# A change to a kernel

A Trainium2 kernel in Tile for eight cores. Each change is traced through the code before it is run; then its result is given, and at the end why.

## The inputs

From the reference program:

~~~python
kernel_name = 'mk_decoder_postln_d1_seqx_r4_4fc5f6'
~~~

The reference program's inputs, by name, type and shape, before any split over the cores:

~~~text
x: bfloat16 [2, 512, 1024]
ctx_4096: bfloat16 [2, 1024, 1024]
L0_attn_wq: bfloat16 [4096, 1024]
L0_attn_wk: bfloat16 [1024, 1024]
L0_attn_wv: bfloat16 [1024, 1024]
L0_attn_wo: bfloat16 [1024, 4096]
L0_xattn_x1_scale: bfloat16 [1]
L0_xattn_x1_zp: bfloat16 [1]
L0_xattn_x2_scale: bfloat16 [1]
L0_xattn_x2_zp: bfloat16 [1]
L0_ffn_w_gate: bfloat16 [2752, 1024]
L0_ffn_w_up: bfloat16 [2752, 1024]
L0_ffn_w_down: bfloat16 [1024, 2752]
~~~

## The kernel

This version passes the check below.

~~~python
import concourse.bass as bass
from concourse import mybir
from concourse.masks import make_identity
BF = mybir.dt.bfloat16
F32 = mybir.dt.float32
I32 = mybir.dt.int32
ALU = mybir.AluOpType
ACTF = mybir.ActivationFunctionType
AX = mybir.AxisListType
ENG = mybir.EngineType
G8 = [list(range(8))]
MAGIC = 12582912.0
ALL = ("core_a", "core_b", "hbm")
def input_shard_spec():
    return {
        "ctx_4096": ("core_a", None, None),
        "L0_attn_wq": (ALL, None),
        "L0_attn_wk": (ALL, None),
        "L0_attn_wv": (ALL, None),
        "L0_attn_wo": (None, ALL),
        "L0_ffn_w_gate": (ALL, None),
        "L0_ffn_w_up": (ALL, None),
        "L0_ffn_w_down": (None, ALL),
    }
def kernel(tc, ins, outs):
    nc = tc.nc
    x, ctx, out = ins["x"], ins["ctx_4096"], outs[0]
    wq, wk, wv, wo = (ins["L0_attn_" + n] for n in ("wq", "wk", "wv", "wo"))
    wg, wu, wd = (ins["L0_ffn_w_" + n] for n in ("gate", "up", "down"))
    sb = tc.sbuf_pool(name="sb", bufs=1)
    wk2 = tc.sbuf_pool(name="wk2", bufs=2)
    psS = tc.psum_pool(name="psS", bufs=2)
    psM = tc.psum_pool(name="psM", bufs=3)
    psT = tc.psum_pool(name="psT", bufs=1)
    man = tc.manual_schedule(engines={ENG.PE, ENG.DVE, ENG.Activation, ENG.SP, ENG.Pool})
    with sb as sb, wk2 as wp, psS as psS, psM as psM, psT as psT, man:
        xT = [sb.tile([128, 8, 512], BF, name=f"xT{h}", tag=f"xT{h}") for h in range(2)]
        wqT = sb.tile([128, 8, 512], BF, name="wqT")
        wkT = sb.tile([128, 8, 128], BF, name="wkT")
        wvT = sb.tile([128, 8, 128], BF, name="wvT")
        woT = sb.tile([128, 4, 1024], BF, name="woT")
        wgT = sb.tile([128, 8, 352], BF, name="wgT")
        wuT = sb.tile([128, 8, 352], BF, name="wuT")
        tailT = sb.tile([128, 2, 8, 16], BF, name="tailT")
        wdT = sb.tile([128, 3, 1024], BF, name="wdT")
        KT = sb.tile([128, 2, 512], BF, name="KT")
        V = sb.tile([128, 2, 4, 128], BF, name="V")
        cr = sb.tile([128, 8, 1024], BF, name="cr", tag="big0")
        cq = sb.tile([128, 8, 1024], BF, name="cq", tag="big1")
        xo = [sb.tile([128, 512], BF, name=f"xo{h}") for h in range(2)]
        QT = [sb.tile([128, 4, 512], BF, name=f"QT{h}") for h in range(2)]
        OT = [sb.tile([128, 4, 512], BF, name=f"OT{h}") for h in range(2)]
        red = [[sb.tile([128, 512], BF, name=f"red{i}{h}") for h in range(2)] for i in range(2)]
        part = [sb.tile([128, 4, 1024], BF, name=f"part{h}") for h in range(2)]
        x2f = [sb.tile([128, 512], F32, name=f"x2f{h}") for h in range(2)]
        allx = [None, None]
        ident = sb.tile([128, 128], BF, name="ident")
        make_identity(nc, ident[:])
        mask = sb.tile([128, 256], BF, name="mask")
        nc.gpsimd.memset(mask[:], 0.0)
        nc.gpsimd.affine_select(out=mask[:], in_=mask[:], compare_op=ALU.is_ge, fill=-1e30,
                                base=128, pattern=[[-1, 256]], channel_multiplier=1)
        nc.gpsimd.affine_select(out=mask[:], in_=mask[:], compare_op=ALU.is_ge, fill=-1e30,
                                base=-1, pattern=[[1, 256]], channel_multiplier=-1)
        mhalf = sb.tile([128, 1], F32, name="mhalf")
        nc.gpsimd.memset(mhalf[:], -0.5)
        fold = sb.tile([128, 128], F32, name="fold")
        nc.gpsimd.memset(fold[:], 0.0)
        for base in (0, 64, -64):
            nc.gpsimd.affine_select(out=fold[:], in_=fold[:], compare_op=ALU.not_equal, fill=0.5,
                                    base=base, pattern=[[-1, 128]], channel_multiplier=1)
        def tx(dst, src):
            nc.sync.dma_start_transpose(out=dst, in_=src)
        def tx_x(h, b):
            tx(xT[h][:, :, b * 256:(b + 1) * 256], x[b, h * 256:(h + 1) * 256, :])
        tx(wkT[:], wk[:, :])
        tx_x(0, 0)
        tx_x(0, 1)
        tx(wvT[:], wv[:, :])
        for g in range(4):
            tx(wqT[:, :, g * 128:(g + 1) * 128], wq[g * 128:(g + 1) * 128, :])
        tx_x(1, 0)
        tx_x(1, 1)
        scb = sb.tile([128, 4], BF, name="scb")
        sc = sb.tile([128, 8], F32, name="sc")
        for j, n in enumerate(("x1_scale", "x1_zp", "x2_scale", "x2_zp")):
            nc.sync.dma_start(out=scb[:, j:j + 1], in_=ins["L0_xattn_" + n][:].partition_broadcast(128))
        for k in range(4):
            nc.sync.dma_start(out=cr[:, 2 * k:2 * k + 2, :], in_=ctx[0, k * 256:(k + 1) * 256, :].rearrange("(a p) d -> p a d", p=128))
        tx(woT[:], wo[:, :])
        pid = nc.sync.partition_id()
        xrows = x.rearrange("b t d -> (b t) d")
        for h in range(2):
            for c in range(2):
                nc.sync.dma_start(out=xo[h][c * 64:(c + 1) * 64, :],
                                  in_=xrows[bass.ds(pid * 64 + (pid // 4) * 256 + h * 256, 64), c * 512:(c + 1) * 512])
        for j, (d, s) in enumerate(((wgT, wg), (wuT, wu))):
            tx(d[:, :, 0:336], s[0:336, :])
            tx(tailT[:, j, :, :], s[328:344, :])
        tx(wdT[:, 0:2, :], wd[:, 0:256])
        tx(wdT[:, 2:3, :], wd[:, 216:344])
        def mm512():
            return psM.tile([128, 512], F32, name="mm")
        def ev(eng, dst, src):
            if eng == "a":
                nc.scalar.copy(out=dst, in_=src)
            else:
                nc.vector.tensor_copy(dst, src)
        def scalars():
            nc.vector.tensor_copy(sc[:, 0:4], scb[:])
            nc.vector.reciprocal(sc[:, 4:5], sc[:, 0:1])
            nc.vector.reciprocal(sc[:, 5:6], sc[:, 2:3])
            nc.vector.tensor_tensor(out=sc[:, 6:7], in0=sc[:, 0:1], in1=sc[:, 2:3], op=ALU.mult)
        def fq_ctx(k):
            v = wp.tile([128, 1024], mybir.dt.int16, name="fqv", bufs=3)
            nc.scalar.activation(out=v[:], in_=cr[:, k, :], func=ACTF.Relu, scale=sc[:, 5:6], bias=sc[:, 3:4])
            nc.vector.tensor_scalar(out=cq[:, k, :], in0=v[:], scalar1=255.0, scalar2=sc[:, 3:4], op0=ALU.min, op1=ALU.subtract)
        def kproj(h):
            ps = mm512()
            for k in range(8):
                nc.tensor.matmul(ps[:], wkT[:, k, :], xT[h][:, k, :], start=k == 0, stop=k == 7)
            ev("v", KT[:, :, h * 256:(h + 1) * 256], ps[:].rearrange("p (b t) -> p b t", b=2))
        def vproj(h):
            ps = mm512()
            for j in range(4):
                for k in range(8):
                    nc.tensor.matmul(ps[:, j * 128:(j + 1) * 128], xT[h][:, k, j * 128:(j + 1) * 128],
                                     wvT[:, k, :], start=k == 0, stop=k == 7)
            ev("v", V[:, :, 2 * h:2 * h + 2, :], ps[:].rearrange("p (b t n) -> p b t n", b=2, t=2))
        def qproj(h, g):
            ps = mm512()
            for k in range(8):
                nc.tensor.matmul(ps[:], wqT[:, k, g * 128:(g + 1) * 128], xT[h][:, k, :], start=k == 0, stop=k == 7)
            nc.scalar.mul(out=QT[h][:, g, :], in_=ps[:], mul=128.0 ** -0.5)
        class Unit:
            def __init__(self, h, b, qh):
                self.h, self.b = h, b
                self.qb = 2 * h + qh
                self.nb = 2 if self.qb > 0 else 1
                self.W = 128 * self.nb
                self.m0 = 256 - self.W
                self.q0 = b * 256 + qh * 128
            def s1(self):
                h, b, qb, W, m0, q0 = self.h, self.b, self.qb, self.W, self.m0, self.q0
                S = self.S = psS.tile([128, 4, 256], F32, name="S")
                for g2 in range(2):
                    nc.tensor.matmul(S[:, 2 * g2:2 * g2 + 2, m0:256], ident[:],
                                     mask[:, m0:256].unsqueeze(1).to_broadcast([128, 2, W]), start=True, stop=False, skip_group_check=True)
                for g in range(4):
                    nc.tensor.matmul(S[:, g, m0:256], QT[h][:, g, q0:q0 + 128], KT[:, b, qb * 128 + 128 - W:qb * 128 + 128],
                                     start=False, stop=True, skip_group_check=True)
            def s2a(self):
                S, m0 = self.S, self.m0
                nm = wp.tile([128, 4], F32, name="nm")
                nc.vector.tensor_reduce(out=nm[:], in_=S[:, :, m0:256], axis=AX.X, op=ALU.max, negate=True)
                P = self.P = wp.tile([128, 4, 256], BF, name="P")
                sm = self.sm = wp.tile([128, 4], F32, name="sm")
                for g in range(4):
                    nc.scalar.activation(out=P[:, g, m0:256], in_=S[:, g, m0:256], func=ACTF.Exp, bias=nm[:, g:g + 1],
                                         scale=1.0, accum_out=sm[:, g:g + 1])
            def s2b(self):
                P, m0 = self.P, self.m0
                rs = wp.tile([128, 4], F32, name="rs")
                nc.vector.reciprocal(rs[:], self.sm[:])
                for g in range(4):
                    nc.vector.tensor_scalar(out=P[:, g, m0:256], in0=P[:, g, m0:256], scalar1=rs[:, g:g + 1], scalar2=None, op0=ALU.mult)
            def s3(self, eng="a"):
                P, m0, nb = self.P, self.m0, self.nb
                PTp = psT.tile([128, 2, 4, 128], BF, name="pt")
                for n in range(nb):
                    for g in range(4):
                        nc.tensor.transpose(PTp[:, n, g, :], P[:, g, m0 + n * 128:m0 + (n + 1) * 128], ident[:])
                PT = self.PT = wp.tile([128, 2, 4, 128], BF, name="PTs")
                ev(eng, PT[:, 0:nb], PTp[:, 0:nb])
            def s4(self, eng="v"):
                h, b, qb, nb, q0 = self.h, self.b, self.qb, self.nb, self.q0
                po = mm512()
                for n in range(nb):
                    nc.tensor.matmul(po[:], V[:, b, qb - nb + 1 + n, :], self.PT[:, n, :, :].rearrange("p g q -> p (g q)"),
                                     start=n == 0, stop=n == nb - 1)
                ev(eng, OT[h][:, :, q0:q0 + 128], po[:].rearrange("p (g q) -> p g q", g=4))
        def tsel(ap, t):
            return ap.rearrange("p (j t) -> p j t", t=4)[:, :, t]
        def rs_piece(i, h, c):
            src = part[h][:, :, c * 512:(c + 1) * 512]
            dst = red[i][h][c * 64:(c + 1) * 64, :]
            with tc.collective(replica_groups=G8, shared_outs=[dst], shared_ins=[src], sems=1) as cc:
                (s,) = cc.sems
                inc = cc.remote_dma_broadcast_einops(dst, src, remote_sem=s,
                                                     reduce="R (S i) t d -> S (i t) d", op=ALU.add, sizes={"S": 8})
                cc.wait_inc(s, inc, acquire=[dst], acquire_for_writing=[src])
        def proj(h, lhs, rhsT, nk, c, t, eng):
            ps = mm512()
            for k in range(nk):
                nc.tensor.matmul(ps[:], tsel(lhs[:, k, :], t), rhsT[:, k, c * 512:(c + 1) * 512], start=k == 0, stop=k == nk - 1)
            ev(eng, part[h][:, t, c * 512:(c + 1) * 512], ps[:])
        def wo_t(h, c, t):
            proj(h, OT[h], woT, 4, c, t, "va"[t % 2])
        def ln(dst, y):
            st = wp.tile([128, 6], F32, name="st")
            nc.vector.bn_stats(st[:], y)
            mv = wp.tile([128, 2], F32, name="mv")
            nc.vector.bn_aggr(mv[:], st[:])
            fp = psT.tile([128, 2], F32, name="pt")
            nc.tensor.matmul(fp[:], fold[:], mv[:], start=True, stop=True)
            ms = wp.tile([128, 4], F32, name="ms")
            nc.vector.tensor_copy(ms[:, 0:2], fp[:])
            nc.vector.tensor_tensor(out=ms[:, 2:3], in0=mv[:, 0:1], in1=ms[:, 0:1], op=ALU.subtract)
            nc.vector.scalar_tensor_tensor(out=ms[:, 3:4], in0=ms[:, 2:3], scalar=ms[:, 2:3], in1=ms[:, 1:2], op0=ALU.mult, op1=ALU.add)
            nc.vector.tensor_scalar(out=ms[:, 3:4], in0=ms[:, 3:4], scalar1=1e-5, scalar2=None, op0=ALU.add)
            rstd = wp.tile([128, 1], F32, name="rstd")
            nc.gpsimd.tensor_tensor(out=rstd[:], in0=ms[:, 3:4], in1=mhalf[:], op=ALU.pow)
            nc.vector.tensor_scalar(out=dst, in0=y, scalar1=ms[:, 0:1], scalar2=rstd[:, 0:1], op0=ALU.subtract, op1=ALU.mult)
        def transp(src):
            tp = psT.tile([128, 4, 128], BF, name="pt")
            for k in range(4):
                nc.tensor.transpose(tp[:, k, :], src[:, k * 128:(k + 1) * 128], ident[:])
            return tp
        mids = [{}, {}]
        def mid1(h):
            y = wp.tile([128, 512], F32, name="y")
            nc.vector.tensor_tensor(out=y[:], in0=red[0][h][:], in1=xo[h][:], op=ALU.add)
            x1 = mids[h]["x1"] = wp.tile([128, 512], F32, name="x1")
            ln(x1[:], y[:])
            v = wp.tile([128, 512], F32, name="fqw")
            q1 = mids[h]["q1"] = wp.tile([128, 512], BF, name="q1")
            nc.vector.tensor_scalar(out=v[:], in0=x1[:], scalar1=sc[:, 4:5], scalar2=sc[:, 1:2], op0=ALU.mult, op1=ALU.add)
            nc.vector.tensor_scalar(out=v[:], in0=v[:], scalar1=0.0, scalar2=MAGIC, op0=ALU.max, op1=ALU.add)
            nc.vector.tensor_scalar(out=v[:], in0=v[:], scalar1=MAGIC + 255.0, scalar2=-MAGIC, op0=ALU.min, op1=ALU.add)
            nc.vector.tensor_scalar(out=q1[:], in0=v[:], scalar1=sc[:, 1:2], scalar2=None, op0=ALU.subtract)
        def mid2(h):
            tp = transp(mids[h]["q1"])
            q1T = wp.tile([128, 4, 128], BF, name="q1T")
            ev("a", q1T[:], tp[:])
            ps = mm512()
            for kk in range(8):
                for c in range(2):
                    nc.tensor.matmul(ps[c * 64:(c + 1) * 64, :], q1T[:, kk % 4, (kk // 4) * 64:(kk // 4) * 64 + 64],
                                     cq[:, kk, c * 512:(c + 1) * 512], start=kk == 0, stop=kk == 7,
                                     tile_position=(0, c * 64), skip_group_check=True)
            y2 = wp.tile([128, 512], F32, name="y")
            nc.vector.scalar_tensor_tensor(out=y2[:], in0=ps[:], scalar=sc[:, 6:7], in1=mids[h]["x1"][:], op0=ALU.mult, op1=ALU.add)
            ln(x2f[h][:], y2[:])
            x2b = wp.tile([128, 512], BF, name="x2b")
            nc.scalar.copy(out=x2b[:], in_=x2f[h][:])
            mids[h]["x2b"] = x2b
        def mid3(h):
            tp = transp(mids[h]["x2b"])
            x2T = wp.tile([128, 512], BF, name="x2T")
            ev("a", x2T[:], tp[:].rearrange("p k c -> p (k c)"))
            allx[h] = sb.tile([128, 8, 512], BF, name=f"allx{h}", tag=f"xT{h}")
            with tc.collective(replica_groups=G8, shared_outs=[allx[h][:]], sems=1) as cc:
                (s,) = cc.sems
                inc = cc.remote_dma_broadcast_einops(allx[h][:], x2T[:], remote_sem=s, repeat="R p f -> S p R f")
                cc.wait_inc(s, inc, acquire=[allx[h][:]])
        def trunc_clip(dst, v, scale):
            ab = wp.tile([128, 512], F32, name="ab")
            sg = wp.tile([128, 512], BF, name="sg")
            nc.scalar.activation(out=ab[:], in_=v, func=ACTF.Abs, scale=scale)
            nc.scalar.activation(out=sg[:], in_=v, func=ACTF.Sign)
            nc.vector.tensor_scalar(out=ab[:], in0=ab[:], scalar1=128.0, scalar2=256.0, op0=ALU.min, op1=ALU.add)
            abi = ab[:].bitcast(I32)
            nc.vector.tensor_scalar(out=abi, in0=abi, scalar1=-32768, scalar2=None, op0=ALU.bitwise_and)
            nc.vector.scalar_tensor_tensor(out=dst, in0=ab[:], scalar=-256.0, in1=sg[:], op0=ALU.add, op1=ALU.mult)
            nc.vector.tensor_scalar(out=dst, in0=dst, scalar1=127.0, scalar2=None, op0=ALU.min)
        I0 = (0, 128, 216)
        inter = [None, None]
        def gu(h, it):
            if it == 0:
                inter[h] = wp.tile([128, 3, 512], BF, name="inter")
            pg, pu = mm512(), mm512()
            for dst, w in ((pg, wgT), (pu, wuT)):
                for kk in range(8):
                    o = (kk % 4) * 128 + (kk // 4) * 64
                    nc.tensor.matmul(dst[:], w[:, kk, I0[it]:I0[it] + 128], allx[h][:, :, o:o + 64], start=kk == 0, stop=kk == 7)
            sil = wp.tile([128, 512], F32, name="sil")
            nc.scalar.activation(out=sil[:], in_=pg[:], func=ACTF.Silu, scale=1.0 / 128.0)
            v = wp.tile([128, 512], F32, name="vv")
            nc.vector.tensor_tensor(out=v[:], in0=sil[:], in1=pu[:], op=ALU.mult)
            trunc_clip(inter[h][:, it, :], v[:], 1.0)
        def down(h, c):
            for t in range(4):
                proj(h, inter[h], wdT, 3, c, t, "va"[t % 2])
            rs_piece(1, h, c)
        def fin(h):
            dq = wp.tile([128, 512], BF, name="dq")
            trunc_clip(dq[:], red[1][h][:], 128.0)
            y = wp.tile([128, 512], F32, name="y")
            nc.vector.tensor_tensor(out=y[:], in0=x2f[h][:], in1=dq[:], op=ALU.add)
            ob = wp.tile([128, 512], BF, name="ob")
            ln(ob[:], y[:])
            fo = sb.tile([128, 8, 512], BF, name=f"fo{h}", tag=f"big{h}")
            with tc.collective(replica_groups=G8, shared_outs=[fo[:]], sems=1) as cc:
                (s,) = cc.sems
                inc = cc.remote_dma_broadcast_einops(fo[:], ob[:], remote_sem=s, repeat="R p f -> S p R f")
                cc.wait_inc(s, inc, acquire=[fo[:]])
            for b in range(2):
                for c in range(2):
                    nc.sync.dma_start(
                        out=out[b, h * 256:(h + 1) * 256, c * 512:(c + 1) * 512].rearrange("(j t) d -> t j d", t=64),
                        in_=fo[c * 64:(c + 1) * 64, b * 4:(b + 1) * 4, :])
        U = [Unit(h, b, qh) for h in range(2) for b in range(2) for qh in range(2)]
        A, B = 0, 1
        kproj(A)
        vproj(A)
        for g in range(4):
            qproj(A, g)
        U[0].s1()
        U[0].s2a()
        kproj(B)
        U[1].s1()
        U[0].s2b()
        U[1].s2a()
        vproj(B)
        U[0].s3()
        U[1].s2b()
        U[0].s4()
        U[2].s1()
        U[2].s2a()
        qproj(B, 0)
        U[1].s3()
        U[2].s2b()
        U[1].s4()
        U[3].s1()
        U[3].s2a()
        qproj(B, 1)
        U[2].s3()
        U[3].s2b()
        U[2].s4()
        scalars()
        fq_ctx(0)
        qproj(B, 2)
        U[3].s3()
        U[3].s4()
        qproj(B, 3)
        U[4].s1()
        U[4].s2a()
        wo_t(A, 0, 0)
        wo_t(A, 0, 1)
        U[4].s2b()
        U[5].s1()
        U[5].s2a()
        wo_t(A, 0, 2)
        wo_t(A, 0, 3)
        rs_piece(0, A, 0)
        U[4].s3()
        U[5].s2b()
        wo_t(A, 1, 0)
        U[4].s4()
        wo_t(A, 1, 1)
        U[5].s3()
        wo_t(A, 1, 2)
        U[5].s4()
        wo_t(A, 1, 3)
        rs_piece(0, A, 1)
        U[6].s1()
        U[6].s2a()
        U[7].s1()
        U[6].s2b()
        U[7].s2a()
        fq_ctx(1)
        fq_ctx(2)
        fq_ctx(3)
        U[6].s3()
        U[7].s2b()
        U[6].s4()
        fq_ctx(4)
        fq_ctx(5)
        U[7].s3()
        fq_ctx(6)
        U[7].s4()
        fq_ctx(7)
        mid1(A)
        for t in range(4):
            wo_t(B, 0, t)
        rs_piece(0, B, 0)
        mid2(A)
        for t in range(4):
            wo_t(B, 1, t)
        rs_piece(0, B, 1)
        mid3(A)
        for j, d in enumerate((wgT, wuT)):
            nc.vector.tensor_copy(d[:, :, 336:344], tailT[:, j, :, 8:16])
        nc.vector.memset(wdT[0:40, 2, :], 0.0)
        gu(A, 0)
        mid1(B)
        gu(A, 1)
        mid2(B)
        gu(A, 2)
        mid3(B)
        down(A, 0)
        down(A, 1)
        gu(B, 0)
        fin(A)
        gu(B, 1)
        gu(B, 2)
        down(B, 0)
        down(B, 1)
        fin(B)
~~~

## The check

Each version is built for the chip and then run in the instruction-level simulator with its race detector on. The run must end, and the outputs must be finite and agree with the reference within bounds. A version can fail by a data race, a semaphore race, a deadlock, NaN or inf, wrong values, a read of memory that it has not written, or a refusal by the build. The simulator fills memory that was never written with NaN and refuses most reads of bytes that still belong to an earlier tile. Tile gives a tile its slot at its first write; tiles of one tag take their slots in the order in which the code first writes them, while other ready work may be reordered; a deadlock over slots is found when the kernel is built.

## Change 1, to the kernel above

~~~diff
--- before.py
+++ after.py
@@ -3,13 +3,12 @@
 from concourse.masks import make_identity
 BF = mybir.dt.bfloat16
 F32 = mybir.dt.float32
-I32 = mybir.dt.int32
+I16 = mybir.dt.int16
 ALU = mybir.AluOpType
 ACTF = mybir.ActivationFunctionType
 AX = mybir.AxisListType
 ENG = mybir.EngineType
 G8 = [list(range(8))]
-MAGIC = 12582912.0
 ALL = ("core_a", "core_b", "hbm")
 def input_shard_spec():
     return {
@@ -62,8 +61,6 @@
                                 base=128, pattern=[[-1, 256]], channel_multiplier=1)
         nc.gpsimd.affine_select(out=mask[:], in_=mask[:], compare_op=ALU.is_ge, fill=-1e30,
                                 base=-1, pattern=[[1, 256]], channel_multiplier=-1)
-        mhalf = sb.tile([128, 1], F32, name="mhalf")
-        nc.gpsimd.memset(mhalf[:], -0.5)
         fold = sb.tile([128, 128], F32, name="fold")
         nc.gpsimd.memset(fold[:], 0.0)
         for base in (0, 64, -64):
@@ -75,30 +72,34 @@
             tx(xT[h][:, :, b * 256:(b + 1) * 256], x[b, h * 256:(h + 1) * 256, :])
         tx(wkT[:], wk[:, :])
         tx_x(0, 0)
+        tx(wvT[:], wv[:, :])
         tx_x(0, 1)
-        tx(wvT[:], wv[:, :])
         for g in range(4):
             tx(wqT[:, :, g * 128:(g + 1) * 128], wq[g * 128:(g + 1) * 128, :])
-        tx_x(1, 0)
-        tx_x(1, 1)
         scb = sb.tile([128, 4], BF, name="scb")
         sc = sb.tile([128, 8], F32, name="sc")
         for j, n in enumerate(("x1_scale", "x1_zp", "x2_scale", "x2_zp")):
             nc.sync.dma_start(out=scb[:, j:j + 1], in_=ins["L0_xattn_" + n][:].partition_broadcast(128))
-        for k in range(4):
+        tx_x(1, 0)
+        tx_x(1, 1)
+        tx(woT[:], wo[:, :])
+        def ld_ctx(k):
             nc.sync.dma_start(out=cr[:, 2 * k:2 * k + 2, :], in_=ctx[0, k * 256:(k + 1) * 256, :].rearrange("(a p) d -> p a d", p=128))
-        tx(woT[:], wo[:, :])
+        ld_ctx(0)
+        ld_ctx(1)
+        for j, (d, s) in enumerate(((wgT, wg), (wuT, wu))):
+            tx(d[:, :, 0:336], s[0:336, :])
+            tx(tailT[:, j, :, :], s[328:344, :])
+        tx(wdT[:, 0:2, :], wd[:, 0:256])
+        tx(wdT[:, 2:3, :], wd[:, 216:344])
+        ld_ctx(2)
+        ld_ctx(3)
         pid = nc.sync.partition_id()
         xrows = x.rearrange("b t d -> (b t) d")
         for h in range(2):
             for c in range(2):
                 nc.sync.dma_start(out=xo[h][c * 64:(c + 1) * 64, :],
                                   in_=xrows[bass.ds(pid * 64 + (pid // 4) * 256 + h * 256, 64), c * 512:(c + 1) * 512])
-        for j, (d, s) in enumerate(((wgT, wg), (wuT, wu))):
-            tx(d[:, :, 0:336], s[0:336, :])
-            tx(tailT[:, j, :, :], s[328:344, :])
-        tx(wdT[:, 0:2, :], wd[:, 0:256])
-        tx(wdT[:, 2:3, :], wd[:, 216:344])
         def mm512():
             return psM.tile([128, 512], F32, name="mm")
         def ev(eng, dst, src):
@@ -112,288 +113,367 @@
             nc.vector.reciprocal(sc[:, 5:6], sc[:, 2:3])
             nc.vector.tensor_tensor(out=sc[:, 6:7], in0=sc[:, 0:1], in1=sc[:, 2:3], op=ALU.mult)
         def fq_ctx(k):
-            v = wp.tile([128, 1024], mybir.dt.int16, name="fqv", bufs=3)
+            v = wp.tile([128, 1024], I16, name="fqv", bufs=3)
             nc.scalar.activation(out=v[:], in_=cr[:, k, :], func=ACTF.Relu, scale=sc[:, 5:6], bias=sc[:, 3:4])
             nc.vector.tensor_scalar(out=cq[:, k, :], in0=v[:], scalar1=255.0, scalar2=sc[:, 3:4], op0=ALU.min, op1=ALU.subtract)
-        def kproj(h):
+        warm = sb.tile([128, 512], BF, name="warm")
+        nc.vector.memset(warm[:], 0.0)
+        def warmup(n):
+            ps = mm512()
+            for i in range(n):
+                nc.tensor.matmul(ps[:], warm[:, 0:128], warm[:], start=True, stop=True)
+        def kproj(h, bs=(0, 1)):
+            o, n = bs[0] * 256, len(bs) * 256
             ps = mm512()
             for k in range(8):
-                nc.tensor.matmul(ps[:], wkT[:, k, :], xT[h][:, k, :], start=k == 0, stop=k == 7)
-            ev("v", KT[:, :, h * 256:(h + 1) * 256], ps[:].rearrange("p (b t) -> p b t", b=2))
-        def vproj(h):
-            ps = mm512()
-            for j in range(4):
+                nc.tensor.matmul(ps[:, 0:n], wkT[:, k, :], xT[h][:, k, o:o + n], start=k == 0, stop=k == 7)
+            ev("v", KT[:, bs[0]:bs[0] + len(bs), h * 256:(h + 1) * 256], ps[:, 0:n].rearrange("p (b t) -> p b t", t=256))
+        def vproj(h, bs=(0, 1)):
+            ps = mm512()
+            for j in range(2 * len(bs)):
+                o = (bs[0] * 2 + j) * 128
                 for k in range(8):
-                    nc.tensor.matmul(ps[:, j * 128:(j + 1) * 128], xT[h][:, k, j * 128:(j + 1) * 128],
+                    nc.tensor.matmul(ps[:, j * 128:(j + 1) * 128], xT[h][:, k, o:o + 128],
                                      wvT[:, k, :], start=k == 0, stop=k == 7)
-            ev("v", V[:, :, 2 * h:2 * h + 2, :], ps[:].rearrange("p (b t n) -> p b t n", b=2, t=2))
+            ev("v", V[:, bs[0]:bs[0] + len(bs), 2 * h:2 * h + 2, :],
+               ps[:, 0:256 * len(bs)].rearrange("p (b t n) -> p b t n", t=2, n=128))
         def qproj(h, g):
             ps = mm512()
             for k in range(8):
                 nc.tensor.matmul(ps[:], wqT[:, k, g * 128:(g + 1) * 128], xT[h][:, k, :], start=k == 0, stop=k == 7)
             nc.scalar.mul(out=QT[h][:, g, :], in_=ps[:], mul=128.0 ** -0.5)
         class Unit:
-            def __init__(self, h, b, qh):
-                self.h, self.b = h, b
-                self.qb = 2 * h + qh
-                self.nb = 2 if self.qb > 0 else 1
-                self.W = 128 * self.nb
-                self.m0 = 256 - self.W
-                self.q0 = b * 256 + qh * 128
+            def __init__(self, h, b, gp):
+                self.h, self.b, self.gp = h, b, gp
+                self.m0 = [128 if 2 * h + qh == 0 else 0 for qh in range(2)]
             def s1(self):
-                h, b, qb, W, m0, q0 = self.h, self.b, self.qb, self.W, self.m0, self.q0
+                h, b, gp = self.h, self.b, self.gp
                 S = self.S = psS.tile([128, 4, 256], F32, name="S")
-                for g2 in range(2):
-                    nc.tensor.matmul(S[:, 2 * g2:2 * g2 + 2, m0:256], ident[:],
+                for qh in range(2):
+                    m0, qb = self.m0[qh], 2 * h + qh
+                    W = 256 - m0
+                    nc.tensor.matmul(S[:, 2 * qh:2 * qh + 2, m0:256], ident[:],
                                      mask[:, m0:256].unsqueeze(1).to_broadcast([128, 2, W]), start=True, stop=False, skip_group_check=True)
-                for g in range(4):
-                    nc.tensor.matmul(S[:, g, m0:256], QT[h][:, g, q0:q0 + 128], KT[:, b, qb * 128 + 128 - W:qb * 128 + 128],
-                                     start=False, stop=True, skip_group_check=True)
+                    for g in range(2):
+                        nc.tensor.matmul(S[:, 2 * qh + g, m0:256], QT[h][:, 2 * gp + g, b * 256 + qh * 128:b * 256 + qh * 128 + 128],
+                                         KT[:, b, qb * 128 + 128 - W:qb * 128 + 128], start=False, stop=True, skip_group_check=True)
             def s2a(self):
                 S, m0 = self.S, self.m0
                 nm = wp.tile([128, 4], F32, name="nm")
-                nc.vector.tensor_reduce(out=nm[:], in_=S[:, :, m0:256], axis=AX.X, op=ALU.max, negate=True)
                 P = self.P = wp.tile([128, 4, 256], BF, name="P")
                 sm = self.sm = wp.tile([128, 4], F32, name="sm")
+                if self.h == 0:
+                    for qh in range(2):
+                        nc.vector.tensor_reduce(out=nm[:, 2 * qh:2 * qh + 2], in_=S[:, 2 * qh:2 * qh + 2, m0[qh]:256], axis=AX.X, op=ALU.max, negate=True)
+                else:
+                    nc.vector.tensor_reduce(out=nm[:], in_=S[:], axis=AX.X, op=ALU.max, negate=True)
                 for g in range(4):
-                    nc.scalar.activation(out=P[:, g, m0:256], in_=S[:, g, m0:256], func=ACTF.Exp, bias=nm[:, g:g + 1],
+                    m = m0[g // 2]
+                    nc.scalar.activation(out=P[:, g, m:256], in_=S[:, g, m:256], func=ACTF.Exp, bias=nm[:, g:g + 1],
                                          scale=1.0, accum_out=sm[:, g:g + 1])
             def s2b(self):
-                P, m0 = self.P, self.m0
+                P = self.P
                 rs = wp.tile([128, 4], F32, name="rs")
                 nc.vector.reciprocal(rs[:], self.sm[:])
                 for g in range(4):
-                    nc.vector.tensor_scalar(out=P[:, g, m0:256], in0=P[:, g, m0:256], scalar1=rs[:, g:g + 1], scalar2=None, op0=ALU.mult)
+                    m = self.m0[g // 2]
+                    nc.vector.tensor_scalar(out=P[:, g, m:256], in0=P[:, g, m:256], scalar1=rs[:, g:g + 1], scalar2=None, op0=ALU.mult)
             def s3(self, eng="a"):
-                P, m0, nb = self.P, self.m0, self.nb
+                P, m0 = self.P, self.m0
                 PTp = psT.tile([128, 2, 4, 128], BF, name="pt")
-                for n in range(nb):
+                PT = self.PT = wp.tile([128, 2, 4, 128], BF, name="PTs")
+                for n in (1, 0):
                     for g in range(4):
-                        nc.tensor.transpose(PTp[:, n, g, :], P[:, g, m0 + n * 128:m0 + (n + 1) * 128], ident[:])
-                PT = self.PT = wp.tile([128, 2, 4, 128], BF, name="PTs")
-                ev(eng, PT[:, 0:nb], PTp[:, 0:nb])
+                        if n * 128 >= m0[g // 2]:
+                            nc.tensor.transpose(PTp[:, n, g, :], P[:, g, n * 128:(n + 1) * 128], ident[:])
+                if self.h == 0:
+                    ev(eng, PT[:, 1], PTp[:, 1])
+                    ev(eng, PT[:, 0, 2:4], PTp[:, 0, 2:4])
+                else:
+                    ev(eng, PT[:], PTp[:])
             def s4(self, eng="v"):
-                h, b, qb, nb, q0 = self.h, self.b, self.qb, self.nb, self.q0
+                h, b, gp = self.h, self.b, self.gp
                 po = mm512()
-                for n in range(nb):
-                    nc.tensor.matmul(po[:], V[:, b, qb - nb + 1 + n, :], self.PT[:, n, :, :].rearrange("p g q -> p (g q)"),
-                                     start=n == 0, stop=n == nb - 1)
-                ev(eng, OT[h][:, :, q0:q0 + 128], po[:].rearrange("p (g q) -> p g q", g=4))
+                for qh in range(2):
+                    qb = 2 * h + qh
+                    ns = [n for n in range(2) if n * 128 >= self.m0[qh]]
+                    for n in ns:
+                        nc.tensor.matmul(po[:, qh * 256:(qh + 1) * 256], V[:, b, qb - 1 + n, :],
+                                         self.PT[:, n, 2 * qh:2 * qh + 2, :].rearrange("p g q -> p (g q)"),
+                                         start=n == ns[0], stop=n == 1)
+                ev(eng, OT[h][:, 2 * gp:2 * gp + 2, b * 256:(b + 1) * 256].rearrange("p g (t q) -> p g t q", t=2),
+                   po[:].rearrange("p (t g q) -> p g t q", t=2, g=2))
         def tsel(ap, t):
             return ap.rearrange("p (j t) -> p j t", t=4)[:, :, t]
+        turn = [0]
+        def coll(**kw):
+            turn[0] += 1
+            return tc.collective(replica_groups=G8, sems=1, stream=f"s{turn[0] % 3}", **kw)
         def rs_piece(i, h, c):
             src = part[h][:, :, c * 512:(c + 1) * 512]
             dst = red[i][h][c * 64:(c + 1) * 64, :]
-            with tc.collective(replica_groups=G8, shared_outs=[dst], shared_ins=[src], sems=1) as cc:
+            with coll(shared_outs=[dst], shared_ins=[src]) as cc:
                 (s,) = cc.sems
                 inc = cc.remote_dma_broadcast_einops(dst, src, remote_sem=s,
                                                      reduce="R (S i) t d -> S (i t) d", op=ALU.add, sizes={"S": 8})
                 cc.wait_inc(s, inc, acquire=[dst], acquire_for_writing=[src])
-        def proj(h, lhs, rhsT, nk, c, t, eng):
+        def proj(h, lhs, rhsT, nk, c, t, eng, mul=None):
             ps = mm512()
             for k in range(nk):
                 nc.tensor.matmul(ps[:], tsel(lhs[:, k, :], t), rhsT[:, k, c * 512:(c + 1) * 512], start=k == 0, stop=k == nk - 1)
-            ev(eng, part[h][:, t, c * 512:(c + 1) * 512], ps[:])
+            dst = part[h][:, t, c * 512:(c + 1) * 512]
+            if mul is None:
+                ev(eng, dst, ps[:])
+            elif eng == "a":
+                nc.scalar.mul(out=dst, in_=ps[:], mul=mul)
+            else:
+                nc.vector.tensor_scalar(out=dst, in0=ps[:], scalar1=mul, scalar2=None, op0=ALU.mult)
         def wo_t(h, c, t):
             proj(h, OT[h], woT, 4, c, t, "va"[t % 2])
-        def ln(dst, y):
+        def ln1(y):
             st = wp.tile([128, 6], F32, name="st")
             nc.vector.bn_stats(st[:], y)
             mv = wp.tile([128, 2], F32, name="mv")
             nc.vector.bn_aggr(mv[:], st[:])
-            fp = psT.tile([128, 2], F32, name="pt")
-            nc.tensor.matmul(fp[:], fold[:], mv[:], start=True, stop=True)
+            return mv
+        def ln2(mv):
+            fp = mm512()
+            nc.tensor.matmul(fp[:, 0:2], fold[:], mv[:], start=True, stop=True)
             ms = wp.tile([128, 4], F32, name="ms")
-            nc.vector.tensor_copy(ms[:, 0:2], fp[:])
-            nc.vector.tensor_tensor(out=ms[:, 2:3], in0=mv[:, 0:1], in1=ms[:, 0:1], op=ALU.subtract)
-            nc.vector.scalar_tensor_tensor(out=ms[:, 3:4], in0=ms[:, 2:3], scalar=ms[:, 2:3], in1=ms[:, 1:2], op0=ALU.mult, op1=ALU.add)
-            nc.vector.tensor_scalar(out=ms[:, 3:4], in0=ms[:, 3:4], scalar1=1e-5, scalar2=None, op0=ALU.add)
-            rstd = wp.tile([128, 1], F32, name="rstd")
-            nc.gpsimd.tensor_tensor(out=rstd[:], in0=ms[:, 3:4], in1=mhalf[:], op=ALU.pow)
-            nc.vector.tensor_scalar(out=dst, in0=y, scalar1=ms[:, 0:1], scalar2=rstd[:, 0:1], op0=ALU.subtract, op1=ALU.mult)
+            nc.vector.tensor_tensor(out=ms[:, 0:1], in0=mv[:, 0:1], in1=fp[:, 0:1], op=ALU.subtract)
+            nc.vector.scalar_tensor_tensor(out=ms[:, 1:2], in0=ms[:, 0:1], scalar=ms[:, 0:1], in1=fp[:, 1:2], op0=ALU.mult, op1=ALU.add)
+            nc.vector.tensor_copy(ms[:, 3:4], fp[:, 0:1])
+            nc.gpsimd.tensor_scalar(out=ms[:, 2:3], in0=ms[:, 1:2], scalar1=1e-5, scalar2=-0.5, op0=ALU.add, op1=ALU.pow)
+            return ms
+        def ln3(dst, y, ms):
+            nc.vector.tensor_scalar(out=dst, in0=y, scalar1=ms[:, 3:4], scalar2=ms[:, 2:3], op0=ALU.subtract, op1=ALU.mult)
         def transp(src):
             tp = psT.tile([128, 4, 128], BF, name="pt")
             for k in range(4):
                 nc.tensor.transpose(tp[:, k, :], src[:, k * 128:(k + 1) * 128], ident[:])
             return tp
-        mids = [{}, {}]
-        def mid1(h):
-            y = wp.tile([128, 512], F32, name="y")
-            nc.vector.tensor_tensor(out=y[:], in0=red[0][h][:], in1=xo[h][:], op=ALU.add)
-            x1 = mids[h]["x1"] = wp.tile([128, 512], F32, name="x1")
-            ln(x1[:], y[:])
-            v = wp.tile([128, 512], F32, name="fqw")
-            q1 = mids[h]["q1"] = wp.tile([128, 512], BF, name="q1")
-            nc.vector.tensor_scalar(out=v[:], in0=x1[:], scalar1=sc[:, 4:5], scalar2=sc[:, 1:2], op0=ALU.mult, op1=ALU.add)
-            nc.vector.tensor_scalar(out=v[:], in0=v[:], scalar1=0.0, scalar2=MAGIC, op0=ALU.max, op1=ALU.add)
-            nc.vector.tensor_scalar(out=v[:], in0=v[:], scalar1=MAGIC + 255.0, scalar2=-MAGIC, op0=ALU.min, op1=ALU.add)
-            nc.vector.tensor_scalar(out=q1[:], in0=v[:], scalar1=sc[:, 1:2], scalar2=None, op0=ALU.subtract)
-        def mid2(h):
-            tp = transp(mids[h]["q1"])
-            q1T = wp.tile([128, 4, 128], BF, name="q1T")
-            ev("a", q1T[:], tp[:])
-            ps = mm512()
-            for kk in range(8):
-                for c in range(2):
-                    nc.tensor.matmul(ps[c * 64:(c + 1) * 64, :], q1T[:, kk % 4, (kk // 4) * 64:(kk // 4) * 64 + 64],
-                                     cq[:, kk, c * 512:(c + 1) * 512], start=kk == 0, stop=kk == 7,
-                                     tile_position=(0, c * 64), skip_group_check=True)
-            y2 = wp.tile([128, 512], F32, name="y")
-            nc.vector.scalar_tensor_tensor(out=y2[:], in0=ps[:], scalar=sc[:, 6:7], in1=mids[h]["x1"][:], op0=ALU.mult, op1=ALU.add)
-            ln(x2f[h][:], y2[:])
-            x2b = wp.tile([128, 512], BF, name="x2b")
-            nc.scalar.copy(out=x2b[:], in_=x2f[h][:])
-            mids[h]["x2b"] = x2b
-        def mid3(h):
-            tp = transp(mids[h]["x2b"])
-            x2T = wp.tile([128, 512], BF, name="x2T")
-            ev("a", x2T[:], tp[:].rearrange("p k c -> p (k c)"))
-            allx[h] = sb.tile([128, 8, 512], BF, name=f"allx{h}", tag=f"xT{h}")
-            with tc.collective(replica_groups=G8, shared_outs=[allx[h][:]], sems=1) as cc:
-                (s,) = cc.sems
-                inc = cc.remote_dma_broadcast_einops(allx[h][:], x2T[:], remote_sem=s, repeat="R p f -> S p R f")
-                cc.wait_inc(s, inc, acquire=[allx[h][:]])
-        def trunc_clip(dst, v, scale):
-            ab = wp.tile([128, 512], F32, name="ab")
+        class Mid:
+            def __init__(self, h):
+                self.h = h
+            def a(self):
+                h = self.h
+                y = self.y = wp.tile([128, 512], F32, name="y")
+                nc.vector.tensor_tensor(out=y[:], in0=red[0][h][:], in1=xo[h][:], op=ALU.add)
+                self.mv = ln1(y[:])
+            def b(self):
+                ms = ln2(self.mv)
+                x1 = self.x1 = wp.tile([128, 512], F32, name="x1")
+                ln3(x1[:], self.y[:], ms)
+                v = wp.tile([128, 512], I16, name="fqw")
+                q1 = self.q1 = wp.tile([128, 512], BF, name="q1")
+                nc.vector.tensor_scalar(out=v[:], in0=x1[:], scalar1=sc[:, 4:5], scalar2=sc[:, 1:2], op0=ALU.mult, op1=ALU.add)
+                nc.vector.tensor_scalar(out=v[:], in0=v[:], scalar1=0.0, scalar2=255.0, op0=ALU.max, op1=ALU.min)
+                nc.vector.tensor_scalar(out=q1[:], in0=v[:], scalar1=sc[:, 1:2], scalar2=None, op0=ALU.subtract)
+            def c(self):
+                tp = transp(self.q1)
+                q1T = self.q1T = wp.tile([128, 4, 128], BF, name="q1T")
+                ev("a", q1T[:], tp[:])
+            def d(self):
+                ps = mm512()
+                for kk in range(8):
+                    for c in range(2):
+                        nc.tensor.matmul(ps[c * 64:(c + 1) * 64, :], self.q1T[:, kk % 4, (kk // 4) * 64:(kk // 4) * 64 + 64],
+                                         cq[:, kk, c * 512:(c + 1) * 512], start=kk == 0, stop=kk == 7,
+                                         tile_position=(0, c * 64), skip_group_check=True)
+                y2 = self.y = wp.tile([128, 512], F32, name="y")
+                nc.vector.scalar_tensor_tensor(out=y2[:], in0=ps[:], scalar=sc[:, 6:7], in1=self.x1[:], op0=ALU.mult, op1=ALU.add)
+                self.mv = ln1(y2[:])
+            def e(self):
+                ms = ln2(self.mv)
+                x2b = self.x2b = wp.tile([128, 512], BF, name="x2b")
+                ln3(x2b[:], self.y[:], ms)
+                ln3(x2f[self.h][:], self.y[:], ms)
+            def f(self):
+                h = self.h
+                tp = transp(self.x2b)
+                x2T = wp.tile([128, 512], BF, name="x2T")
+                ev("a", x2T[:], tp[:].rearrange("p k c -> p (k c)"))
+                allx[h] = sb.tile([128, 8, 512], BF, name=f"allx{h}", tag=f"xT{h}")
+                with coll(shared_outs=[allx[h][:]]) as cc:
+                    (s,) = cc.sems
+                    inc = cc.remote_dma_broadcast_einops(allx[h][:], x2T[:], remote_sem=s, repeat="R p f -> S p R f")
+                    cc.wait_inc(s, inc, acquire=[allx[h][:]])
+        def trunc_clip(dst, v):
             sg = wp.tile([128, 512], BF, name="sg")
-            nc.scalar.activation(out=ab[:], in_=v, func=ACTF.Abs, scale=scale)
+            w = wp.tile([128, 512], I16, name="tw")
             nc.scalar.activation(out=sg[:], in_=v, func=ACTF.Sign)
-            nc.vector.tensor_scalar(out=ab[:], in0=ab[:], scalar1=128.0, scalar2=256.0, op0=ALU.min, op1=ALU.add)
-            abi = ab[:].bitcast(I32)
-            nc.vector.tensor_scalar(out=abi, in0=abi, scalar1=-32768, scalar2=None, op0=ALU.bitwise_and)
-            nc.vector.scalar_tensor_tensor(out=dst, in0=ab[:], scalar=-256.0, in1=sg[:], op0=ALU.add, op1=ALU.mult)
-            nc.vector.tensor_scalar(out=dst, in0=dst, scalar1=127.0, scalar2=None, op0=ALU.min)
+            nc.vector.scalar_tensor_tensor(out=w[:], in0=sg[:], scalar=-(0.5 - 2.0 ** -16), in1=v, op0=ALU.mult, op1=ALU.add)
+            nc.vector.tensor_scalar(out=dst, in0=w[:], scalar1=-128.0, scalar2=127.0, op0=ALU.max, op1=ALU.min)
         I0 = (0, 128, 216)
         inter = [None, None]
-        def gu(h, it):
+        gate = {}
+        def gu_mm(w, h, it):
+            ps = mm512()
+            for kk in range(8):
+                o = (kk % 4) * 128 + (kk // 4) * 64
+                nc.tensor.matmul(ps[:], w[:, kk, I0[it]:I0[it] + 128], allx[h][:, :, o:o + 64], start=kk == 0, stop=kk == 7)
+            return ps
+        def ga(h, it):
             if it == 0:
                 inter[h] = wp.tile([128, 3, 512], BF, name="inter")
-            pg, pu = mm512(), mm512()
-            for dst, w in ((pg, wgT), (pu, wuT)):
-                for kk in range(8):
-                    o = (kk % 4) * 128 + (kk // 4) * 64
-                    nc.tensor.matmul(dst[:], w[:, kk, I0[it]:I0[it] + 128], allx[h][:, :, o:o + 64], start=kk == 0, stop=kk == 7)
-            sil = wp.tile([128, 512], F32, name="sil")
+            pg = gu_mm(wgT, h, it)
+            sil = gate[h, it] = wp.tile([128, 512], F32, name="sil")
             nc.scalar.activation(out=sil[:], in_=pg[:], func=ACTF.Silu, scale=1.0 / 128.0)
+        def up(h, it):
+            pu = gu_mm(wuT, h, it)
             v = wp.tile([128, 512], F32, name="vv")
-            nc.vector.tensor_tensor(out=v[:], in0=sil[:], in1=pu[:], op=ALU.mult)
-            trunc_clip(inter[h][:, it, :], v[:], 1.0)
+            nc.vector.tensor_tensor(out=v[:], in0=gate[h, it][:], in1=pu[:], op=ALU.mult)
+            trunc_clip(inter[h][:, it, :], v[:])
         def down(h, c):
             for t in range(4):
-                proj(h, inter[h], wdT, 3, c, t, "va"[t % 2])
+                proj(h, inter[h], wdT, 3, c, t, "va"[t % 2], 128.0)
             rs_piece(1, h, c)
-        def fin(h):
-            dq = wp.tile([128, 512], BF, name="dq")
-            trunc_clip(dq[:], red[1][h][:], 128.0)
-            y = wp.tile([128, 512], F32, name="y")
-            nc.vector.tensor_tensor(out=y[:], in0=x2f[h][:], in1=dq[:], op=ALU.add)
-            ob = wp.tile([128, 512], BF, name="ob")
-            ln(ob[:], y[:])
-            fo = sb.tile([128, 8, 512], BF, name=f"fo{h}", tag=f"big{h}")
-            with tc.collective(replica_groups=G8, shared_outs=[fo[:]], sems=1) as cc:
-                (s,) = cc.sems
-                inc = cc.remote_dma_broadcast_einops(fo[:], ob[:], remote_sem=s, repeat="R p f -> S p R f")
-                cc.wait_inc(s, inc, acquire=[fo[:]])
-            for b in range(2):
-                for c in range(2):
-                    nc.sync.dma_start(
-                        out=out[b, h * 256:(h + 1) * 256, c * 512:(c + 1) * 512].rearrange("(j t) d -> t j d", t=64),
-                        in_=fo[c * 64:(c + 1) * 64, b * 4:(b + 1) * 4, :])
-        U = [Unit(h, b, qh) for h in range(2) for b in range(2) for qh in range(2)]
+        class Fin:
+            def __init__(self, h):
+                self.h = h
+            def a(self):
+                h = self.h
+                dq = wp.tile([128, 512], BF, name="dq")
+                trunc_clip(dq[:], red[1][h][:])
+                y = self.y = wp.tile([128, 512], F32, name="y")
+                nc.vector.tensor_tensor(out=y[:], in0=x2f[h][:], in1=dq[:], op=ALU.add)
+                self.mv = ln1(y[:])
+            def b(self):
+                h = self.h
+                ms = ln2(self.mv)
+                ob = wp.tile([128, 512], BF, name="ob")
+                ln3(ob[:], self.y[:], ms)
+                fo = self.fo = sb.tile([128, 8, 512], BF, name=f"fo{h}", tag=f"big{h}")
+                with coll(shared_outs=[fo[:]]) as cc:
+                    (s,) = cc.sems
+                    inc = cc.remote_dma_broadcast_einops(fo[:], ob[:], remote_sem=s, repeat="R p f -> S p R f")
+                    cc.wait_inc(s, inc, acquire=[fo[:]])
+            def c(self):
+                h = self.h
+                for b in range(2):
+                    for c in range(2):
+                        nc.sync.dma_start(
+                            out=out[b, h * 256:(h + 1) * 256, c * 512:(c + 1) * 512].rearrange("(j t) d -> t j d", t=64),
+                            in_=self.fo[c * 64:(c + 1) * 64, b * 4:(b + 1) * 4, :])
+        U = [Unit(h, b, gp) for h in range(2) for gp in range(2) for b in range(2)]
         A, B = 0, 1
-        kproj(A)
-        vproj(A)
-        for g in range(4):
-            qproj(A, g)
+        M, F = [Mid(0), Mid(1)], [Fin(0), Fin(1)]
+        warmup(10)
+        kproj(A, (0,))
+        vproj(A, (0,))
+        kproj(A, (1,))
+        vproj(A, (1,))
+        qproj(A, 0)
+        qproj(A, 1)
         U[0].s1()
         U[0].s2a()
-        kproj(B)
+        qproj(A, 2)
         U[1].s1()
+        U[1].s2a()
         U[0].s2b()
-        U[1].s2a()
-        vproj(B)
+        qproj(A, 3)
         U[0].s3()
         U[1].s2b()
+        kproj(B)
         U[0].s4()
+        U[1].s3()
         U[2].s1()
         U[2].s2a()
-        qproj(B, 0)
-        U[1].s3()
-        U[2].s2b()
+        vproj(B)
         U[1].s4()
         U[3].s1()
         U[3].s2a()
-        qproj(B, 1)
+        U[2].s2b()
+        qproj(B, 0)
         U[2].s3()
         U[3].s2b()
+        qproj(B, 1)
         U[2].s4()
+        U[3].s3()
         scalars()
-        fq_ctx(0)
-        qproj(B, 2)
-        U[3].s3()
-        U[3].s4()
-        qproj(B, 3)
         U[4].s1()
         U[4].s2a()
-        wo_t(A, 0, 0)
-        wo_t(A, 0, 1)
+        U[3].s4()
+        fq_ctx(0)
+        fq_ctx(1)
+        for t in range(4):
+            wo_t(A, 0, t)
+        rs_piece(0, A, 0)
         U[4].s2b()
         U[5].s1()
         U[5].s2a()
-        wo_t(A, 0, 2)
-        wo_t(A, 0, 3)
-        rs_piece(0, A, 0)
-        U[4].s3()
+        wo_t(A, 1, 0)
+        wo_t(A, 1, 1)
         U[5].s2b()
-        wo_t(A, 1, 0)
-        U[4].s4()
-        wo_t(A, 1, 1)
-        U[5].s3()
         wo_t(A, 1, 2)
-        U[5].s4()
         wo_t(A, 1, 3)
         rs_piece(0, A, 1)
+        U[4].s3()
+        fq_ctx(2)
+        fq_ctx(3)
+        qproj(B, 2)
+        U[4].s4()
+        U[5].s3()
+        qproj(B, 3)
+        U[5].s4()
         U[6].s1()
         U[6].s2a()
         U[7].s1()
         U[6].s2b()
         U[7].s2a()
-        fq_ctx(1)
-        fq_ctx(2)
-        fq_ctx(3)
+        fq_ctx(4)
+        fq_ctx(5)
+        M[A].a()
+        M[A].b()
         U[6].s3()
         U[7].s2b()
+        fq_ctx(6)
         U[6].s4()
-        fq_ctx(4)
-        fq_ctx(5)
         U[7].s3()
-        fq_ctx(6)
+        fq_ctx(7)
         U[7].s4()
-        fq_ctx(7)
-        mid1(A)
-        for t in range(4):
-            wo_t(B, 0, t)
+        M[A].c()
+        wo_t(B, 0, 0)
+        M[A].d()
+        wo_t(B, 0, 1)
+        wo_t(B, 0, 2)
+        wo_t(B, 0, 3)
         rs_piece(0, B, 0)
-        mid2(A)
-        for t in range(4):
-            wo_t(B, 1, t)
+        M[A].e()
+        wo_t(B, 1, 0)
+        wo_t(B, 1, 1)
+        M[A].f()
+        wo_t(B, 1, 2)
+        wo_t(B, 1, 3)
         rs_piece(0, B, 1)
-        mid3(A)
         for j, d in enumerate((wgT, wuT)):
             nc.vector.tensor_copy(d[:, :, 336:344], tailT[:, j, :, 8:16])
         nc.vector.memset(wdT[0:40, 2, :], 0.0)
-        gu(A, 0)
-        mid1(B)
-        gu(A, 1)
-        mid2(B)
-        gu(A, 2)
-        mid3(B)
+        ga(A, 0)
+        up(A, 0)
+        M[B].a()
+        ga(A, 1)
+        M[B].b()
+        up(A, 1)
+        M[B].c()
+        ga(A, 2)
+        M[B].d()
+        up(A, 2)
+        M[B].e()
         down(A, 0)
+        M[B].f()
         down(A, 1)
-        gu(B, 0)
-        fin(A)
-        gu(B, 1)
-        gu(B, 2)
+        ga(B, 0)
+        up(B, 0)
+        F[A].a()
+        ga(B, 1)
+        F[A].b()
+        up(B, 1)
+        ga(B, 2)
+        up(B, 2)
         down(B, 0)
+        F[A].c()
         down(B, 1)
-        fin(B)
+        F[B].a()
+        F[B].b()
+        F[B].c()
~~~

### Trace

1. Hunks in order.
- Header: `I32` and `MAGIC` go, `I16` comes.
- `mhalf` goes.
- Loads on the sync queue are reordered; `ld_ctx` is new.
- `warm` [128,512] BF and `warmup` are new.
- `kproj`/`vproj` take a batch tuple.
- `Unit` is now (h, b, gp): two heads by two query blocks per S, P, PT tile.
- `coll` rotates `stream` over s0, s1, s2.
- `proj` takes a `mul`.
- `ln` splits into ln1/ln2/ln3; `fp` moves from psT to psM; the pow becomes a gpsimd `tensor_scalar`.
- `mid1..3` become class Mid, with `fqw` in int16.
- `trunc_clip` goes through int16 tile `tw`.
- `gu` splits into `ga`/`up`; `fin` becomes Fin a/b/c; the call order changes.

2. Names. Do removed names survive? `MAGIC`, `mhalf`, `mids`, `I32`, `abi` and `rstd` have no remaining use. Mid's methods a..f do not collide with its attributes h, y, mv, x1, q1, q1T, x2b; Fin's a, b, c do not collide with h, y, mv, fo. Unit's attribute `b` has no method of that name.

3. Space. PSUM: S is 4 KiB, two banks, times 2 = 4; mm 3; pt 1; total 8 banks, as before. SBUF: `warm` adds 1 KiB and `tw` 2 KiB; `ab` frees 4 KiB and `fqw` shrinks by 2 KiB. The total falls.

4. Projections. `kproj(A,(1,))`: o=256, n=256, writes `KT[:, 1:2, 0:256]` from `ps[:, 0:256]` viewed [128,1,256]; shapes agree. `vproj(A,(1,))`: j=0,1 gives o=256, 384, the rows of batch 1, into V[:,1:2,0:2,:]. Each group's start clears bits over the bank, but the earlier groups in it are already complete. Full calls with (0,1) reduce to the old indices.

5. Scores. U[0] is h=0, b=0, gp=0, m0=[128,0]. For qh=0: the mask matmul covers S[:,0:2,128:256] with start, then heads 0,1 add onto it with KT[:,0,0:128]. For qh=1: S[:,2:4,0:256] lies in the second bank, keys 0:256. The second start therefore cannot clear the first bank's bits, since the zero region is the 2 KiB bank, as the Trainium skill's PSUM page states. For h=1, qh=1: qb=3, keys 256:512, inside 512. The mask keeps its offset of 128 keys before the query block.

6. Does anything read the unwritten S[:,0:2,0:128] for h=0? `s2a` takes two reduces, over `m0[qh]:256`; Exp and `s2b` use `m0[g // 2]`. For h=1 the whole S is written, so `in_=S[:]` is sound. `s3` for h=0 transposes n=1 for four groups and n=0 only for g=2,3; the copies are `PT[:, 1]` and `PT[:, 0, 2:4]`. `s4` with qh=0 has ns=[1] and reads PT[:,1,0:2]; qh=1 reads n=0,1 at 2:4. No unwritten byte is reached.

7. `s4` indices. h=0, qh=0: V block qb-1+1=0. qh=1: blocks 0,1. h=1, qh=0: 1,2; qh=1: 2,3. po columns are t*256+g*128+q, matching "p (t g q) -> p g t q", and the OT target takes heads 2gp, 2gp+1 and batch b. The qh=1 start clears bits when the qh=0 sum is already final, so nothing is lost.

8. Producers in call order. U[0], U[1] need Q heads 0,1 of A: `qproj(A, 0)`, `qproj(A, 1)` precede. U[2] needs heads 2,3: `qproj(A, 3)` precedes `U[2].s1()`. U[4] needs KT of B and heads 0,1 of B: present. U[6] follows `qproj(B, 3)`. `U[4].s4` follows `vproj(B)`. `wo_t(A, 0, 0)` follows `U[3].s4()`; `wo_t(B, ...)` follows `U[7].s4()`. `scalars()` precedes `fq_ctx(0)`, and `fq_ctx(7)` precedes `M[A].d()`, so cq is complete.

9. Slots, a build deadlock? P has 2: U[2].s2a needs U[0].s3, done; U[3] needs U[1].s3, done; U[4] needs U[2].s3; U[5] needs U[3].s3; U[6] needs U[4].s3; U[7] needs U[5].s3; all are earlier. PTs: U[2].s3 needs U[0].s4, U[3].s3 needs U[1].s4, up to U[7].s3 needing U[5].s4; all earlier. S: each s1 follows the s2a two units back. y: M[A].a, M[A].d, then M[B].a takes the first slot, last read in M[A].b. M[B].d takes M[A].d's slot, last read in M[A].e. F[A].a takes M[B].a's slot, free after M[B].b. mm tiles, that of `warmup` apart, are each drained in the same routine that fills them or, for `gu_mm`, in its caller. `allx0` takes xT0 after `qproj(A, 3)`; `allx1` takes xT1 after `qproj(B, 3)`. fo0 takes cr's slot after `fq_ctx(7)`; fo1 takes cq's after `M[B].d()`. No slot needs a later instruction.

10. `warmup`. `warm` is memset in full on VectorE; ten matmuls overwrite one mm tile that nobody reads. The zeros are finite and the tile is simply released.

11. LayerNorm. fp0 is the mean of both halves and fp1 the mean variance. ms0 = mv0-fp0 is half the difference of means; ms1 = ms0²+fp1; pow gives ms2; ms3 is the mean. `ln3` subtracts ms3 and multiplies by ms2. Each VectorE instruction has one PSUM input; the gpsimd one touches only SBUF `ms`, so the ban on GpSimd with PSUM is kept.

12. Rounding. `trunc_clip`: v=1 gives 1-0.499985=0.500015, to 1; v=2 gives 1.500015, to 2; v=0.9 gives 0.400015, to 0; v=-128.7 gives -128.2, to -128; v=127 gives 126.500015, to 127. This holds if VectorE's fp32 to int16 write rounds to nearest; the old `fqv` already depended on such a write, by ScalarE. Beyond 32767 it must saturate; the Trainium skill does not say, and the input scales are not printed. This is the open numeric risk. Scaling by 128 before the bf16 reduce only shifts exponents, so it equals the old scale in Abs. In Mid.b, the rounding before the 0..255 clamp gives the same integers as MAGIC did.

13. Collectives. Sequence: rs A0 s1, rs A1 s2, rs B0 s0, allx A s1, rs B1 s2, down A0 s0, allx B s1, down A1 s2, fo A s0, down B0 s1, down B1 s2, fo B s0. Every core runs the same order. Each takes one semaphore by `sems=1` and has its own destination, red halves c=0 and c=1 being disjoint partitions. `acquire=[dst], acquire_for_writing=[src]` still orders the readers and the later writes of part[h]. The implementation of `stream` is not printed.

14. Do moved transposes meet remote writes? All `tx` calls still stand before every collective, and Tile serializes transposes against remote sends. The later tail copies and `nc.vector.memset(wdT[0:40, 2, :], 0.0)` follow their loads and precede `ga(A, 0)`.

15. Weighing. No certain fault appears in indices, slots or written bytes. Remaining doubts are int16 conversion of large values and concurrent streams. The riskiest new access is the read of the partly written PT for h=0, closed by `ns = [n for n in range(2) if n * 128 >= self.m0[qh]]`. The forecast is a pass.

Verdict before the run: it passes the check (chance of passing: 79 in 100).

### Result

The version was refused by the build.

~~~text
AssertionError: tensor_scalar on nc.gpsimd: op0=add and op1=pow must each be one of bypass, add, subtract, mult, max, min, is_equal, is_gt, is_ge, is_le, is_lt, the Pool engine's TENSOR_SCALAR op set (neuron-cc: NCC_IXCG966 "Instruction engine check failed (Pool)"; a bit-vector op pair is a Vector-engine-only form there, NCC_IBIR766). not_equal and the bit-vector ops run on nc.vector.tensor_scalar; divide, pow, mod and abs_max on neither engine's tensor_scalar
~~~

## Trying a fix

The message says that the build refuses a `tensor_scalar` on `nc.gpsimd` because `op0=add` and `op1=pow` must each be in a printed list. `add` is in it; `pow` is not, and the message bars `pow` from either engine's `tensor_scalar`. The only such line is in `ln2`, where change 1 fused the addition of 1e-5 and the power of -0.5. The passing kernel added on VectorE, then raised through `nc.gpsimd.tensor_tensor` with `mhalf` as exponent, which the build accepted. Step 11 checked that line for PSUM operands only. A repair can supply the power by an accepted instruction and an exponent tile. Moving the fused line to `nc.vector` would meet the same ban. No other printed `tensor_scalar` uses `pow`, so all five `ln2` calls are mended by one edit there.

~~~diff
--- before.py
+++ after.py
@@ -62,4 +62,6 @@
         nc.gpsimd.affine_select(out=mask[:], in_=mask[:], compare_op=ALU.is_ge, fill=-1e30,
                                 base=-1, pattern=[[1, 256]], channel_multiplier=-1)
+        mhalf = sb.tile([128, 1], F32, name="mhalf")
+        nc.gpsimd.memset(mhalf[:], -0.5)
         fold = sb.tile([128, 128], F32, name="fold")
         nc.gpsimd.memset(fold[:], 0.0)
@@ -244,5 +246,6 @@
             nc.vector.scalar_tensor_tensor(out=ms[:, 1:2], in0=ms[:, 0:1], scalar=ms[:, 0:1], in1=fp[:, 1:2], op0=ALU.mult, op1=ALU.add)
             nc.vector.tensor_copy(ms[:, 3:4], fp[:, 0:1])
-            nc.gpsimd.tensor_scalar(out=ms[:, 2:3], in0=ms[:, 1:2], scalar1=1e-5, scalar2=-0.5, op0=ALU.add, op1=ALU.pow)
+            nc.vector.tensor_scalar(out=ms[:, 1:2], in0=ms[:, 1:2], scalar1=1e-5, scalar2=None, op0=ALU.add)
+            nc.gpsimd.tensor_tensor(out=ms[:, 2:3], in0=ms[:, 1:2], in1=mhalf[:], op=ALU.pow)
             return ms
         def ln3(dst, y, ms):
~~~

The power returns to the instruction form that the passing kernel used, with both inputs [128, 1] in SBUF and fp32. `ms[:, 2:3]` still receives the reciprocal root that `ln3` reads, and `mhalf` costs four bytes per partition before padding. No slot order changes. The refusal came at build time, so it may hide a later fault: int16 conversion of values beyond 32767 in `trunc_clip`, or the three collective streams. Those doubts keep the chance well short of certain. Chance of passing: 75 in 100.

The patched version passed the check.

The run confirms the cause: with the power back on `tensor_tensor`, the build accepts the kernel and the check passes. The patched version was not run on a chip. The patch cures the fault and gives up the fused instruction: each `ln2` call gains one VectorE add. The add alone could have stayed on Pool, whose list has `add`. "all five `ln2` calls" is false: `Mid.b`, `Mid.e` and `Fin.b`, each for A and B, make six.

## Why change 1 failed

The deciding rule is the builder's and stands in the message: the Pool engine accepts an op per instruction form, so each op of its `tensor_scalar` must be in that form's own set. Before the change `nc.gpsimd.tensor_tensor(out=rstd[:], in0=ms[:, 3:4], in1=mhalf[:], op=ALU.pow)` kept the power in the other form, with the exponent as a tensor and the epsilon added apart.

On a chip. The build refuses this version, so no program exists and nothing reaches a chip.

The trace in hindsight. Step 11 is the one that missed the fault. It says "pow gives ms2" and clears the Pool instruction with "the gpsimd one touches only SBUF `ms`". That tests the memory and not the operation: whether Pool accepts `pow` in `tensor_scalar`, as it does in `tensor_tensor`, was never asked.

Step 1 had already noted that "the pow becomes a gpsimd `tensor_scalar`", and the removed lines show the detour through a `mhalf` tile of -0.5 constants. A scalar form would have needed no such tile, which hints at a limit. The printed code does not list the allowed ops.

Step 12 and the weighing named int16 conversion and streams as the open risks. The patched version leaves both as the change made them and passes, so neither was a fault under this check. Step 2 looked at `mhalf` only as a name left without uses.

To carry over. When a change moves an ALU op to another instruction form or engine, check that op against the op set of the new form on that engine, not only its operands' memory; here `pow` passes in Pool's `tensor_tensor` and is refused in its `tensor_scalar`.
